# A change to a kernel

A Trainium2 kernel in Tile for eight cores. Each change is traced through the code before it is run; then its result is given, and at the end why.

## The inputs

From the reference program:

~~~python
kernel_name = 'mk_hybrid_d1_jaxref_r8_0e3858'
~~~

The reference program's inputs, by name, type and shape, before any split over the cores:

~~~text
L0_attn_a_hidden_states: bfloat16 [4, 1024, 128]
L0_attn_a_Wq: bfloat16 [128, 128]
L0_attn_a_bq: bfloat16 [128]
L0_attn_a_Wk: bfloat16 [128, 128]
L0_attn_a_bk: bfloat16 [128]
L0_attn_a_Wv: bfloat16 [128, 128]
L0_attn_a_bv: bfloat16 [128]
L0_attn_a_Wo: bfloat16 [128, 128]
L0_attn_a_bo: bfloat16 [128]
L0_attn_b_Wq: bfloat16 [128, 128]
L0_attn_b_bq: bfloat16 [128]
L0_attn_b_Wk: bfloat16 [128, 128]
L0_attn_b_bk: bfloat16 [128]
L0_attn_b_Wv: bfloat16 [128, 128]
L0_attn_b_bv: bfloat16 [128]
L0_attn_b_Wo: bfloat16 [128, 128]
L0_attn_b_bo: bfloat16 [128]
L0_ffn_gate_w: bfloat16 [32, 128]
L0_ffn_gate_bias: bfloat16 [32]
L0_ffn_expert_gate: bfloat16 [32, 64, 128]
L0_ffn_expert_up: bfloat16 [32, 64, 128]
L0_ffn_expert_down: bfloat16 [32, 128, 64]
L0_ffn_shared_gate: bfloat16 [128, 128]
L0_ffn_shared_up: bfloat16 [128, 128]
L0_ffn_shared_down: bfloat16 [128, 128]
~~~

## The kernel

This version passes the check below.

~~~python
from contextlib import ExitStack
import numpy as np
import ml_dtypes
import concourse.bass as bass
import concourse.tile as tile
from concourse import mybir
from concourse.libnrt import (
    PhysicalAddress,
    get_dma_mask_from_physical,
    logical_to_physical_core_id,
)
from concourse.kernels.custom_comms.operand import DstId, remote_transfer
F32 = mybir.dt.float32
F32R = mybir.dt.float32r
BF16 = mybir.dt.bfloat16
F16 = mybir.dt.float16
I32 = mybir.dt.int32
ACT = mybir.ActivationFunctionType
ALU = mybir.AluOpType
AX = mybir.AxisListType
NC = 8
S, E = 1024, 128
OWN = 512
LH, RH = 25, 9
NK = LH + OWN + RH
QB = 86
NB = 6
SCALE = 8.0 ** -0.5
NEG = -1e30
def input_shard_spec():
    return {"L0_attn_a_hidden_states": (("core_a", "core_b"), None, None)}
def _block(b):
    nq = min(QB, OWN - QB * b)
    return nq, nq + LH + RH
def _mask_table():
    m = np.zeros((2, QB, NB, 128), np.float32)
    for hf in range(2):
        for b in range(NB):
            nq, nk = _block(b)
            i = hf * OWN + QB * b + np.arange(nq)[:, None]
            j = hf * OWN + QB * b - LH + np.arange(nk)[None, :]
            cs = i // 10 * 10
            ce = np.minimum(cs + 10, S)
            ok = ((j >= cs) & (j < ce)) | ((j >= i - 25) & (j < cs))
            ok &= (j >= 0) & (j < S)
            m[hf, :nq, b, :nk] = np.where(ok, 0.0, NEG)
    return m.reshape(2, QB, NB * 128).astype(ml_dtypes.bfloat16)
def _const_f32():
    c = np.zeros((128, 144), np.float32)
    c[:, :128] = np.eye(128)
    for j in range(4):
        c[:, 128 + j] = ((np.arange(128) // 8) % 4 == j) * SCALE
    c[:, 132:140] = -0.5
    return c
def kernel(tc, ins, outs):
    nc = tc.nc
    out = outs[0]
    g = lambda k: ins["L0_" + k]
    V, A, P, T = nc.vector, nc.scalar, nc.gpsimd, nc.tensor
    pid = nc.partition_id()
    hf = pid % 2
    x_in = g("attn_a_hidden_states")
    mask_d = nc.inline_tensor(_mask_table(), name="mask_tab")
    cf_d = nc.inline_tensor(_const_f32(), name="const_f32")
    id_d = nc.inline_tensor(np.eye(128).astype(ml_dtypes.bfloat16), name="ident_b16")
    with (
        nc.allow_low_precision(reason="fp16/bf16 operands with fp32 accumulation"),
        nc.allow_non_contiguous_dma(reason="small bias loads"),
        tc.tile_pool(name="const", bufs=1) as cp,
        tc.tile_pool(name="work", bufs=2) as wp,
        tc.tile_pool(name="big", bufs=1) as bp,
        tc.tile_pool(name="dram", bufs=2, space=bass.MemoryType.DRAM) as dp,
        tc.tile_pool(name="ps_s", bufs=2, space=bass.MemoryType.PSUM) as pss,
        tc.tile_pool(name="ps_m", bufs=2, space=bass.MemoryType.PSUM) as psm,
        tc.tile_pool(name="ps_a", bufs=2, space=bass.MemoryType.PSUM) as psa,
        ExitStack() as ctx,
    ):
        xs = bp.tile([128, OWN], F16, name="xs")
        xr = bp.tile([128, OWN], F16, name="xr")
        gas = [bp.tile([128, 8, 2, E], BF16, name=f"ga{hx}") for hx in range(2)]
        xo = cp.tile([128, 4, E], BF16, name="xo")
        nc.sync.dma_start(
            out=xo[:],
            in_=x_in[0, bass.ds(hf * OWN, OWN), :].rearrange("(t p) e -> p t e", p=128),
        )
        xh = cp.tile([LH + RH, E], BF16, name="xh")
        nc.sync.dma_start(out=xh[0:LH], in_=x_in[0, OWN - LH:OWN, :])
        nc.sync.dma_start(out=xh[LH:LH + RH], in_=x_in[0, OWN:OWN + RH, :])
        cf = cp.tile([128, 144], F32, name="cf")
        nc.scalar.dma_start(out=cf[:], in_=cf_d[:, :])
        ident = cf[:, 0:128]
        hms = cf[:, 128:132]
        nhalf = cf[:, 132:140]
        idb = cp.tile([128, 128], BF16, name="idb")
        nc.scalar.dma_start(out=idb[:], in_=id_d[:, :])
        wT, wn = {}, {}
        small = ("attn_a_Wq", "attn_a_Wk", "attn_a_Wv", "attn_a_Wo",
                 "attn_b_Wq", "attn_b_Wk", "attn_b_Wv", "attn_b_Wo",
                 "ffn_shared_gate", "ffn_shared_up", "ffn_shared_down", "ffn_gate_w")
        for i, k in enumerate(small):
            w = cp.tile([g(k).shape[0], 128], BF16, name=k + "_n")
            (nc.scalar if i < 3 else nc.gpsimd).dma_start(out=w[:], in_=g(k)[:, :])
            wn[k] = w
        dperm = dp.tile([16, 128, 2, 64], BF16, name="dperm")
        for s in range(2):
            nc.sync.dma_start(
                out=dperm[:, :, s], in_=g("ffn_expert_down").rearrange("(e s) h i -> s e h i", s=2)[s])
        egT = cp.tile([128, 16, 128], BF16, name="egT")
        nc.sync.dma_start_transpose(
            egT[:].rearrange("p e i -> p (e i)"), g("ffn_expert_gate").rearrange("e i h -> (e i) h"))
        euT = cp.tile([128, 16, 128], BF16, name="euT")
        nc.sync.dma_start_transpose(
            euT[:].rearrange("p e i -> p (e i)"), g("ffn_expert_up").rearrange("e i h -> (e i) h"))
        edT = cp.tile([128, 16, 128], BF16, name="edT")
        nc.sync.dma_start_transpose(
            edT[:].rearrange("p e h -> p (e h)"), dperm[:].rearrange("e h s i -> (e h) (s i)"))
        def transpose_w(keys, dts):
            ps = psm.tile([128, 512], F32, name="m")
            pb = ps[:].bitcast(BF16)
            for i, k in enumerate(keys):
                n = g(k).shape[0]
                T.transpose(pb[:, 128 * i:128 * i + n], wn[k][:], idb[:n, :n])
            for i, (k, dt) in enumerate(zip(keys, dts)):
                n = g(k).shape[0]
                w = cp.tile([128, n], dt, name=k)
                V.tensor_copy(w[:], pb[:, 128 * i:128 * i + n])
                wT[k] = w
        mk = cp.tile([QB, NB, 128], BF16, name="mk")
        nc.scalar.dma_start(
            out=mk[:],
            in_=mask_d[bass.ds(hf, 1), :, :].rearrange("o q (b k) -> (o q) b k", b=NB))
        bcol_b = cp.tile([128, 4], BF16, name="bcol_b")
        for i, k in enumerate(("attn_a_bq", "attn_a_bv", "attn_b_bq", "attn_b_bk")):
            nc.scalar.dma_start(out=bcol_b[:, i:i + 1], in_=g(k)[:].unsqueeze(1))
        bcol = cp.tile([128, 4], F32, name="bcol")
        P.tensor_copy(bcol[:], bcol_b[:])
        brow = cp.tile([128, 3, 128], BF16, name="brow")
        for i, k in enumerate(("attn_a_bo", "attn_b_bo", "attn_b_bv")):
            nc.scalar.dma_start(out=brow[:, i], in_=g(k)[:].unsqueeze(0).to_broadcast([128, 128]))
        gb_b = cp.tile([128, 32], BF16, name="gb_b")
        nc.scalar.dma_start(out=gb_b[:], in_=g("ffn_gate_bias")[:].unsqueeze(0).to_broadcast([128, 32]))
        transpose_w(small[0:4], [F32] * 4)
        transpose_w(small[4:], [BF16] * 3 + [F32] + [BF16] * 3 + [F32])
        sgT, suT, sdT, gw = (wT["ffn_" + k] for k in ("shared_gate", "shared_up", "shared_down", "gate_w"))
        def layernorm(dst, src, n, t):
            st = wp.tile([128, 4, 6], F32, name="ln_st")
            mv = wp.tile([128, 4, 2], F32, name="ln_mv")
            rs = wp.tile([128, 4], F32, name="ln_rs")
            for i in range(t):
                V.bn_stats(st[:n, i], src[:n, i])
            for i in range(t):
                V.bn_aggr(mv[:n, i], st[:n, i])
            P.tensor_scalar(rs[:n, :t], mv[:n, :t, 1], 1e-5, 1.0, ALU.add, ALU.mult)
            rr = wp.tile([128, 4], F32, name="ln_rr")
            P.tensor_tensor(rr[:n, :t], rs[:n, :t], nhalf[:n, :t], ALU.pow)
            for i in range(t):
                V.tensor_scalar(dst[:n, i], src[:n, i], mv[:n, i, 0:1], rr[:n, i:i + 1],
                                ALU.subtract, ALU.mult)
        xl = bp.tile([128, 4, E], F32, name="xl_a")
        layernorm(xl, xo, 128, 4)
        xlh = bp.tile([128, 1, E], F32, name="xl_h")
        layernorm(xlh, xh[:].unsqueeze(1), LH + RH, 1)
        xT = bp.tile([128, NK], F32, name="xT_a")
        ps = psm.tile([128, 512], F32, name="m")
        for t in range(4):
            T.transpose(ps[:, 128 * t:128 * t + 128], xl[:, t], ident)
        V.tensor_copy(xT[:, LH:LH + OWN], ps[:])
        ps = psm.tile([128, 512], F32, name="m")
        T.transpose(ps[:, 0:LH + RH], xlh[:LH + RH, 0], ident[:LH + RH, :LH + RH])
        V.tensor_copy(xT[:, 0:LH], ps[:, 0:LH])
        V.tensor_copy(xT[:, LH + OWN:], ps[:, LH:LH + RH])
        qm = bp.tile([128, 4, OWN], F32, name="qm_a")
        ps = psm.tile([128, 512], F32, name="m")
        T.matmul(ps[:], lhsT=wT["attn_a_Wq"][:], rhs=xT[:, LH:LH + OWN], start=True, stop=True)
        for j in range(4):
            V.tensor_scalar(qm[:, j], ps[:], bcol[:, 0:1], hms[:, j:j + 1], ALU.add, ALU.mult)
        kT = bp.tile([128, NK], F32, name="kT_a")
        ps = psm.tile([128, 512], F32, name="m")
        T.matmul(ps[:], lhsT=wT["attn_a_Wk"][:], rhs=xT[:, 0:512], start=True, stop=True)
        A.copy(kT[:, 0:512], ps[:])
        ps = psm.tile([128, 512], F32, name="m")
        T.matmul(ps[:, 0:NK - 512], lhsT=wT["attn_a_Wk"][:], rhs=xT[:, 512:], start=True, stop=True)
        A.copy(kT[:, 512:], ps[:, 0:NK - 512])
        oT = bp.tile([128, OWN], F32, name="oT_a")
        for b in range(NB):
            nq, nk = _block(b)
            q0 = QB * b
            psv = psa.tile([128, 512], F32, name="a")
            T.matmul(psv[:nk, 0:128], lhsT=xT[:, q0:q0 + nk], rhs=wT["attn_a_Wv"][:], start=True, stop=True)
            vb = wp.tile([128, 16, 10], F32R, name="vb")
            V.tensor_copy(vb[:nk, :, 0:8], psv[:nk, 0:128].rearrange("p (h d) -> p h d", d=8))
            V.tensor_scalar(vb[:nk, :, 8:10], psv[:nk, 0:32].rearrange("p (h d) -> p h d", d=2),
                            0.0, 1.0, ALU.mult, ALU.add)
            pe = wp.tile([128, 4, 4 * QB], F32R, name="pe")
            for gp in range(2):
                sc = pss.tile([128, 2, 512], F32, name="s")
                for j in range(4):
                    for i in range(2):
                        r = 32 * (2 * gp + i)
                        T.matmul(sc[:nk, i, j * nq:(j + 1) * nq],
                                 lhsT=kT[r:r + 32, q0:q0 + nk], rhs=qm[r:r + 32, j, q0:q0 + nq],
                                 start=(j == 0), stop=False, skip_group_check=True)
                for i in range(2):
                    T.matmul(sc[:nk, i, 0:4 * nq], lhsT=mk[:nq, b, 0:nk],
                             rhs=idb[:nq, 0:nq].unsqueeze(1).to_broadcast([nq, 4, nq]),
                             start=False, stop=True, skip_group_check=True)
                A.activation(pe[:nk, 2 * gp:2 * gp + 2, 0:4 * nq], sc[:nk, :, 0:4 * nq], ACT.Exp)
            acc = psa.tile([128, 512], F32, name="a")
            for h in range(16):
                T.matmul(acc[:nq, h * 10:h * 10 + 10],
                         lhsT=pe[:nk, h // 4, (h % 4) * nq:(h % 4 + 1) * nq], rhs=vb[:nk, h, :],
                         start=True, stop=True, skip_group_check=True)
            av = acc[:nq, 0:160].rearrange("p (h d) -> p h d", d=10)
            rc = wp.tile([128, 16, 1], F32, name="rc")
            V.reciprocal(rc[:nq], av[:, :, 8:9])
            o = wp.tile([128, 16, 8], F32, name="o_a")
            V.tensor_tensor(o[:nq], av[:, :, 0:8], rc[:nq].to_broadcast([nq, 16, 8]), ALU.mult)
            pt = psm.tile([128, 512], F32, name="m")
            T.transpose(pt[:, 0:nq], o[:nq].rearrange("p h d -> p (h d)"), ident[:nq, :nq])
            V.tensor_scalar(oT[:, q0:q0 + nq], pt[:, 0:nq], bcol[:, 1:2], None, ALU.add)
        xb = bp.tile([128, 4, E], F32, name="xb")
        P.tensor_tensor(xb[:], xo[:], brow[:, 0:1].to_broadcast([128, 4, 128]), ALU.add)
        x1 = bp.tile([128, 4, E], F32, name="x1")
        for t in range(4):
            ps = psm.tile([128, 512], F32, name="m")
            T.matmul(ps[:, 0:128], lhsT=oT[:, 128 * t:128 * t + 128], rhs=wT["attn_a_Wo"][:],
                     start=True, stop=True)
            V.tensor_tensor(x1[:, t], ps[:, 0:128], xb[:, t], ALU.add)
        cc = ctx.enter_context(tc.collective(
            replica_groups=[list(range(NC))], sems=3, shared_outs=[xr[:], gas[0][:], gas[1][:]]))
        def moe(xin, hx, dst):
            src = xin[:, 2 * hx:2 * hx + 2]
            xl = wp.tile([128, 2, E], F32, name="xl_m")
            layernorm(xl, src, 128, 2)
            ps = psm.tile([128, 512], F32, name="m")
            for t in range(2):
                T.transpose(ps[:, 128 * t:128 * t + 128], xl[:, t], ident)
            xT32 = wp.tile([128, 256], F32, name="xT32")
            V.tensor_copy(xT32[:], ps[:, 0:256])
            xT16 = wp.tile([128, 256], F16, name="xT16")
            A.copy(xT16[:], ps[:, 0:256])
            pl = psm.tile([128, 512], F32, name="m")
            for t in range(2):
                T.matmul(pl[:, 32 * t:32 * t + 32], lhsT=xT32[:, 128 * t:128 * t + 128], rhs=gw[:],
                         start=True, stop=True, skip_group_check=True)
            sco = wp.tile([128, 2, 32], F32, name="sco")
            A.activation(sco[:].rearrange("p t e -> p (t e)"), pl[:, 0:64], ACT.Tanh, scale=0.5)
            V.tensor_scalar(sco[:], sco[:], 0.5, 0.5, ALU.mult, ALU.add)
            ch = wp.tile([128, 2, 32], F32, name="ch")
            V.tensor_tensor(ch[:], sco[:], gb_b[:].unsqueeze(1).to_broadcast([128, 2, 32]), ALU.add)
            mx = wp.tile([128, 2, 4, 8], F32, name="mx")
            for t in range(2):
                for gr in range(4):
                    V.max(mx[:, t, gr], ch[:, t, 8 * gr:8 * gr + 8])
            gs = wp.tile([128, 2, 8], F32, name="gs")
            V.memset(gs[:], -3e38)
            V.tensor_tensor(gs[:, :, 0:4].unsqueeze(3), mx[:, :, :, 0:1], mx[:, :, :, 1:2], ALU.add)
            gm = wp.tile([128, 2, 8], F32, name="gm")
            for t in range(2):
                V.max(gm[:, t], gs[:, t])
            sel = wp.tile([128, 2, 4], F32, name="sel")
            V.tensor_tensor(sel[:], gs[:, :, 0:4], gm[:, :, 1:2].to_broadcast([128, 2, 4]), ALU.is_ge)
            mkd = wp.tile([128, 2, 32], F32, name="mkd")
            V.tensor_tensor(mkd[:].rearrange("p t (g e) -> p (t g) e", g=4),
                            ch[:].rearrange("p t (g e) -> p (t g) e", g=4),
                            sel[:].rearrange("p t g -> p (t g)").unsqueeze(2).to_broadcast([128, 8, 8]),
                            ALU.mult)
            m8 = wp.tile([128, 2, 8], F32, name="m8")
            rep = wp.tile([128, 2, 32], F32, name="rep")
            for t in range(2):
                V.max(m8[:, t], mkd[:, t])
                V.match_replace(rep[:, t], m8[:, t], mkd[:, t], -1e30)
            wk = wp.tile([128, 2, 32], F32, name="wk")
            V.tensor_tensor(wk[:], mkd[:], rep[:], ALU.not_equal)
            V.tensor_tensor(wk[:], wk[:], sco[:], ALU.mult)
            sm = wp.tile([128, 2], F32, name="sm")
            V.tensor_reduce(sm[:], wk[:], axis=AX.X, op=ALU.add)
            V.tensor_scalar(sm[:], sm[:], 1e-20, 0.4, ALU.add, ALU.mult)
            V.reciprocal(sm[:], sm[:])
            pw = psm.tile([128, 512], F32, name="m")
            for t in range(2):
                V.tensor_scalar(wk[:, t], wk[:, t], sm[:, t:t + 1], None, ALU.mult)
                T.transpose(pw[0:32, 128 * t:128 * t + 128], wk[:, t], ident)
            wTs = wp.tile([32, 256], F16, name="wTs")
            V.tensor_copy(wTs[:], pw[0:32, 0:256])
            wd = dp.tile([32, 256], F16, name="wd")
            nc.sync.dma_start(out=wd[:], in_=wTs[:])
            wB = wp.tile([128, 16, 256], F16, name="wB")
            for s in range(2):
                nc.sync.dma_start(
                    out=wB[64 * s:64 * s + 64],
                    in_=wd[:].rearrange('(e s) t -> s e t', s=2)[s].unsqueeze(0).to_broadcast([64, 16, 256]))
            H = wp.tile([128, 17, 256], F16, name="H")
            for pp in range(9):
                sc = pss.tile([128, 2, 512], F32, name="s")
                n = 2 if pp < 8 else 1
                for k, (we, ws) in enumerate(((egT, sgT), (euT, suT))):
                    for i in range(n):
                        lhsT = we[:, 2 * pp + i] if pp < 8 else ws[:]
                        T.matmul(sc[:, k, 256 * i:256 * i + 256], lhsT=lhsT, rhs=xT16[:],
                                 start=True, stop=True, skip_group_check=True)
                a = wp.tile([128, 512], F16, name="silu")
                A.activation(a[:, 0:256 * n], sc[:, 0, 0:256 * n], ACT.Silu)
                if pp < 8:
                    hu = wp.tile([128, 512], F16, name="hu")
                    V.tensor_tensor(hu[:], a[:], sc[:, 1], ALU.mult)
                    eng = P if pp % 2 == 0 else V
                    eng.tensor_tensor(H[:, 2 * pp:2 * pp + 2].rearrange("p a b -> p (a b)"), hu[:],
                                      wB[:, 2 * pp:2 * pp + 2].rearrange("p a b -> p (a b)"), ALU.mult)
                else:
                    V.tensor_tensor(H[:, 16], a[:, 0:256], sc[:, 1, 0:256], ALU.mult)
            for t in range(2):
                acc = psa.tile([128, 512], F32, name="a")
                for pr in (16, *range(16)):
                    T.matmul(acc[:, 0:128], lhsT=H[:, pr, 128 * t:128 * t + 128],
                             rhs=(edT[:, pr] if pr < 16 else sdT[:]), start=(pr == 16), stop=(pr == 15))
                V.tensor_tensor(dst[:, t], acc[:, 0:128], src[:, t], ALU.add)
        x2 = bp.tile([128, 4, E], F32, name="x2")
        for hx in range(2):
            moe(x1, hx, x2[:, 2 * hx:2 * hx + 2])
        xT3 = bp.tile([128, 2, OWN], F16, name="xT3")
        for hx in range(2):
            xl = wp.tile([128, 2, E], F32, name="xl_m")
            layernorm(xl, x2[:, 2 * hx:2 * hx + 2], 128, 2)
            ps = psm.tile([128, 512], F32, name="m")
            for t in range(2):
                T.transpose(ps[:, 128 * t:128 * t + 128], xl[:, t], ident)
            V.tensor_copy(xT3[:, 0, 256 * hx:256 * hx + 256], ps[:, 0:256])
        V.tensor_copy(xs[:], xT3[:, 0])
        for arm in tc.SwitchCoreId([mybir.EngineType.Pool], n=256):
            dst = logical_to_physical_core_id(arm.logical ^ 1, arm.node_id_4, trn_type="TRN2")
            pa = PhysicalAddress.from_phys(dst)
            mask = get_dma_mask_from_physical(arm.pa.phys, dst)
            cc.remote_dma_fused([remote_transfer(
                dst_ids=[DstId(rid=pa.rid, pnc=pa.pnc)], dma_engine_mask=mask,
                remote_sem=cc.sems[0].sem, src=xs[:], dst=xr[:])])
            cc.wait_inc(cc.sems[0], bin(mask).count("1"), acquire=[xr[:]])
        qb = bp.tile([128, 4, OWN], F16, name="qm_b")
        ps = psm.tile([128, 512], F32, name="m")
        T.matmul(ps[:], lhsT=wT["attn_b_Wq"][:], rhs=xT3[:, 0], start=True, stop=True)
        for j in range(4):
            V.tensor_scalar(qb[:, j], ps[:], bcol[:, 2:3], hms[:, j:j + 1], ALU.add, ALU.mult)
        kb = bp.tile([128, 2, OWN], F16, name="kT_b")
        vp = bp.tile([128, 8, 4, 160], F16, name="vp")
        P.memset(vp[:].rearrange("p a b c -> p (a b c)"), 0.0)
        for src_i, xsrc in ((0, xs), (1, xr)):
            ps = psm.tile([128, 512], F32, name="m")
            T.matmul(ps[:], lhsT=wT["attn_b_Wk"][:], rhs=xsrc[:], start=True, stop=True)
            V.tensor_scalar(kb[:, src_i], ps[:], bcol[:, 3:4], None, ALU.add)
            for t in range(4):
                ps = psm.tile([128, 512], F32, name="m")
                T.matmul(ps[:, 0:128], lhsT=xsrc[:, 128 * t:128 * t + 128], rhs=wT["attn_b_Wv"][:],
                         start=True, stop=True)
                V.tensor_tensor(
                    vp[:, 4 * src_i + t].rearrange("p g (j c) -> p g j c", c=40)[:, :, :, 0:8],
                    ps[:, 0:128].rearrange("p (g j d) -> p g j d", g=4, j=4),
                    brow[:, 2].rearrange("p (g j d) -> p g j d", g=4, j=4), ALU.add)
        x2b = bp.tile([128, 4, E], F32, name="x2b")
        P.tensor_tensor(x2b[:], x2[:], brow[:, 1:2].to_broadcast([128, 4, 128]), ALU.add)
        x3 = bp.tile([128, 4, E], F32, name="x3")
        for qh in range(2):
            qs = slice(256 * qh, 256 * qh + 256)
            oacc = psa.tile([128, 512], F32, name="a")
            for kt in range(8):
                si, t = kt // 4, kt % 4
                e = wp.tile([128, 4, 2, 2, 256], BF16, name="e")
                dn = psm.tile([128, 512], F32, name="m")
                for u in range(4):
                    gp, jj = u % 2, u // 2
                    sc = pss.tile([128, 2, 512], F32, name="s")
                    for jx in range(2):
                        for i in range(2):
                            r = 32 * (2 * gp + i)
                            T.matmul(sc[:, i, 256 * jx:256 * jx + 256],
                                     lhsT=kb[r:r + 32, si, 128 * t:128 * t + 128],
                                     rhs=qb[r:r + 32, 2 * jj + jx, qs],
                                     start=True, stop=True, skip_group_check=True)
                    A.activation(e[:, u].rearrange("p i j q -> p i (j q)"), sc[:], ACT.Exp)
                    for i in range(2):
                        for jx in range(2):
                            T.matmul(dn[:, 0:256], lhsT=idb[:], rhs=e[:, u, i, jx],
                                     start=(u == 0 and i == 0 and jx == 0), stop=(u == 3 and i == 1 and jx == 1))
                rcp = wp.tile([128, 256], BF16, name="rcp")
                V.reciprocal(rcp[:], dn[:, 0:256])
                pn = wp.tile([128, 4, 4, 256], F16, name="pn")
                for u in range(4):
                    eng = P if u == 3 else V
                    eng.tensor_tensor(pn[:, u], e[:, u].rearrange("p i j q -> p (i j) q"),
                                      rcp[:].unsqueeze(1).to_broadcast([128, 4, 256]), ALU.mult)
                for u in range(4):
                    gp, jj = u % 2, u // 2
                    for jx in range(2):
                        for i in range(2):
                            gg, j = 2 * gp + i, 2 * jj + jx
                            T.matmul(oacc[32 * gg:32 * gg + 32, 0:256],
                                     lhsT=vp[:, kt, gg, 32 * j:32 * j + 32], rhs=pn[:, u, 2 * i + jx],
                                     start=(kt == 0 and j == 0), stop=(kt == 7 and j == 3),
                                     skip_group_check=True)
            ob = wp.tile([128, 256], F32, name="ob")
            V.tensor_copy(ob[:], oacc[:, 0:256])
            for t in range(2):
                ps = psm.tile([128, 512], F32, name="m")
                T.matmul(ps[:, 0:128], lhsT=ob[:, 128 * t:128 * t + 128], rhs=wT["attn_b_Wo"][:],
                         start=True, stop=True)
                V.tensor_tensor(x3[:, 2 * qh + t], ps[:, 0:128], x2b[:, 2 * qh + t], ALU.add)
        ov = out.rearrange("b (c t p) e -> p (b c) t e", c=2, p=128)
        for hx in range(2):
            y = bp.tile([128, 2, E], BF16, name=f"y{hx}")
            moe(x3, hx, y)
            ga = gas[hx]
            inc = cc.remote_dma_broadcast_einops(ga[:], y[:], remote_sem=cc.sems[1 + hx],
                                                 repeat="R p t e -> S p R t e")
            cc.wait_inc(cc.sems[1 + hx], inc, acquire=[ga[:]])
            for t in range(2):
                nc.sync.dma_start(out=ov[:, :, 2 * hx + t, :], in_=ga[:, :, t, :])
~~~

## The check

Each version is built for the chip and then run in the instruction-level simulator with its race detector on. The run must end, and the outputs must be finite and agree with the reference within bounds. A version can fail by a data race, a semaphore race, a deadlock, NaN or inf, wrong values, a read of memory that it has not written, or a refusal by the build. The simulator fills memory that was never written with NaN and refuses most reads of bytes that still belong to an earlier tile. Tile gives a tile its slot at its first write; tiles of one tag take their slots in the order in which the code first writes them, while other ready work may be reordered; a deadlock over slots is found when the kernel is built.

## Change 1, to the kernel above

~~~diff
--- before.py
+++ after.py
@@ -69,10 +69,11 @@
         tc.tile_pool(name="const", bufs=1) as cp,
         tc.tile_pool(name="work", bufs=2) as wp,
         tc.tile_pool(name="big", bufs=1) as bp,
+        tc.tile_pool(name="rot3", bufs=3) as rp,
         tc.tile_pool(name="dram", bufs=2, space=bass.MemoryType.DRAM) as dp,
-        tc.tile_pool(name="ps_s", bufs=2, space=bass.MemoryType.PSUM) as pss,
-        tc.tile_pool(name="ps_m", bufs=2, space=bass.MemoryType.PSUM) as psm,
-        tc.tile_pool(name="ps_a", bufs=2, space=bass.MemoryType.PSUM) as psa,
+        tc.tile_pool(name="ps_s", bufs=3, space=bass.MemoryType.PSUM) as pss,
+        tc.tile_pool(name="ps_m", bufs=1, space=bass.MemoryType.PSUM) as psm,
+        tc.tile_pool(name="ps_a", bufs=1, space=bass.MemoryType.PSUM) as psa,
         ExitStack() as ctx,
     ):
         xs = bp.tile([128, OWN], F16, name="xs")
@@ -343,66 +344,86 @@
         kb = bp.tile([128, 2, OWN], F16, name="kT_b")
         vp = bp.tile([128, 8, 4, 160], F16, name="vp")
         P.memset(vp[:].rearrange("p a b c -> p (a b c)"), 0.0)
-        for src_i, xsrc in ((0, xs), (1, xr)):
-            ps = psm.tile([128, 512], F32, name="m")
-            T.matmul(ps[:], lhsT=wT["attn_b_Wk"][:], rhs=xsrc[:], start=True, stop=True)
-            V.tensor_scalar(kb[:, src_i], ps[:], bcol[:, 3:4], None, ALU.add)
-            for t in range(4):
-                ps = psm.tile([128, 512], F32, name="m")
-                T.matmul(ps[:, 0:128], lhsT=xsrc[:, 128 * t:128 * t + 128], rhs=wT["attn_b_Wv"][:],
-                         start=True, stop=True)
-                V.tensor_tensor(
-                    vp[:, 4 * src_i + t].rearrange("p g (j c) -> p g j c", c=40)[:, :, :, 0:8],
-                    ps[:, 0:128].rearrange("p (g j d) -> p g j d", g=4, j=4),
-                    brow[:, 2].rearrange("p (g j d) -> p g j d", g=4, j=4), ALU.add)
         x2b = bp.tile([128, 4, E], F32, name="x2b")
         P.tensor_tensor(x2b[:], x2[:], brow[:, 1:2].to_broadcast([128, 4, 128]), ALU.add)
+        def kv(si, xsrc):
+            ps = pss.tile([128, 2, 512], F32, name="s")
+            T.matmul(ps[:, 0], lhsT=wT["attn_b_Wk"][:], rhs=xsrc[:], start=True, stop=True)
+            for t in range(4):
+                T.matmul(ps[:, 1, 128 * t:128 * t + 128], lhsT=xsrc[:, 128 * t:128 * t + 128],
+                         rhs=wT["attn_b_Wv"][:], start=True, stop=True, skip_group_check=True)
+            V.tensor_scalar(kb[:, si], ps[:, 0], bcol[:, 3:4], None, ALU.add)
+            for t in range(4):
+                V.tensor_tensor(
+                    vp[:, 4 * si + t].rearrange("p g (j c) -> p g j c", c=40)[:, :, :, 0:8],
+                    ps[:, 1, 128 * t:128 * t + 128].rearrange("p (g j d) -> p g j d", g=4, j=4),
+                    brow[:, 2].rearrange("p (g j d) -> p g j d", g=4, j=4), ALU.add)
+        units = [(qh, kt) for qh in range(2) for kt in range(8)]
+        NU = len(units)
+        es, ss, dns, pns, oaccs = {}, {}, {}, {}, {}
         x3 = bp.tile([128, 4, E], F32, name="x3")
-        for qh in range(2):
-            qs = slice(256 * qh, 256 * qh + 256)
-            oacc = psa.tile([128, 512], F32, name="a")
-            for kt in range(8):
-                si, t = kt // 4, kt % 4
-                e = wp.tile([128, 4, 2, 2, 256], BF16, name="e")
-                dn = psm.tile([128, 512], F32, name="m")
-                for u in range(4):
-                    gp, jj = u % 2, u // 2
-                    sc = pss.tile([128, 2, 512], F32, name="s")
-                    for jx in range(2):
-                        for i in range(2):
-                            r = 32 * (2 * gp + i)
-                            T.matmul(sc[:, i, 256 * jx:256 * jx + 256],
-                                     lhsT=kb[r:r + 32, si, 128 * t:128 * t + 128],
-                                     rhs=qb[r:r + 32, 2 * jj + jx, qs],
-                                     start=True, stop=True, skip_group_check=True)
-                    A.activation(e[:, u].rearrange("p i j q -> p i (j q)"), sc[:], ACT.Exp)
-                    for i in range(2):
-                        for jx in range(2):
-                            T.matmul(dn[:, 0:256], lhsT=idb[:], rhs=e[:, u, i, jx],
-                                     start=(u == 0 and i == 0 and jx == 0), stop=(u == 3 and i == 1 and jx == 1))
-                rcp = wp.tile([128, 256], BF16, name="rcp")
-                V.reciprocal(rcp[:], dn[:, 0:256])
-                pn = wp.tile([128, 4, 4, 256], F16, name="pn")
+        def qk(m):
+            qh, kt = units[m // 2]
+            p, si, t = m % 2, kt // 4, kt % 4
+            if p == 0:
+                es[m // 2] = rp.tile([128, 2, 2, 2, 2, 256], BF16, name="e")
+            sc = [pss.tile([128, 2, 512], F32, name="s") for _ in range(2)]
+            for jx in range(2):
+                for gg in range(4):
+                    T.matmul(sc[gg // 2][:, gg % 2, 256 * jx:256 * jx + 256],
+                             lhsT=kb[32 * gg:32 * gg + 32, si, 128 * t:128 * t + 128],
+                             rhs=qb[32 * gg:32 * gg + 32, 2 * p + jx, 256 * qh:256 * qh + 256],
+                             start=True, stop=True, skip_group_check=True)
+            for gp in range(2):
+                A.activation(es[m // 2][:, p, gp].rearrange("p i j q -> p i (j q)"), sc[gp][:], ACT.Exp)
+        def den(m):
+            n, p = m // 2, m % 2
+            if p == 0:
+                dns[n] = psm.tile([128, 512], F32, name="m")
+            for i in range(8):
+                gp, gi, jx = i // 4, i // 2 % 2, i % 2
+                T.matmul(dns[n][:, 0:256], lhsT=idb[:], rhs=es[n][:, p, gp, gi, jx],
+                         start=(p == 0 and i == 0), stop=(p == 1 and i == 7))
+            if p == 1:
+                rcp = rp.tile([128, 256], BF16, name="rcp")
+                V.reciprocal(rcp[:], dns[n][:, 0:256])
+                pns[n] = rp.tile([128, 2, 2, 2, 2, 256], F16, name="pn")
                 for u in range(4):
                     eng = P if u == 3 else V
-                    eng.tensor_tensor(pn[:, u], e[:, u].rearrange("p i j q -> p (i j) q"),
+                    eng.tensor_tensor(pns[n][:, u // 2, u % 2].rearrange("p i j q -> p (i j) q"),
+                                      es[n][:, u // 2, u % 2].rearrange("p i j q -> p (i j) q"),
                                       rcp[:].unsqueeze(1).to_broadcast([128, 4, 256]), ALU.mult)
-                for u in range(4):
-                    gp, jj = u % 2, u // 2
-                    for jx in range(2):
-                        for i in range(2):
-                            gg, j = 2 * gp + i, 2 * jj + jx
-                            T.matmul(oacc[32 * gg:32 * gg + 32, 0:256],
-                                     lhsT=vp[:, kt, gg, 32 * j:32 * j + 32], rhs=pn[:, u, 2 * i + jx],
-                                     start=(kt == 0 and j == 0), stop=(kt == 7 and j == 3),
-                                     skip_group_check=True)
-            ob = wp.tile([128, 256], F32, name="ob")
-            V.tensor_copy(ob[:], oacc[:, 0:256])
-            for t in range(2):
-                ps = psm.tile([128, 512], F32, name="m")
-                T.matmul(ps[:, 0:128], lhsT=ob[:, 128 * t:128 * t + 128], rhs=wT["attn_b_Wo"][:],
-                         start=True, stop=True)
-                V.tensor_tensor(x3[:, 2 * qh + t], ps[:, 0:128], x2b[:, 2 * qh + t], ALU.add)
+        def pv(n):
+            qh, kt = units[n]
+            if kt == 0:
+                oaccs[qh] = psa.tile([128, 512], F32, name="a")
+            for j in range(4):
+                for gg in range(4):
+                    T.matmul(oaccs[qh][32 * gg:32 * gg + 32, 0:256],
+                             lhsT=vp[:, kt, gg, 32 * j:32 * j + 32], rhs=pns[n][:, j // 2, gg // 2, gg % 2, j % 2],
+                             start=(kt == 0 and j == 0), stop=(kt == 7 and j == 3), skip_group_check=True)
+            if kt == 7:
+                ob = wp.tile([128, 256], F32, name="ob")
+                V.tensor_copy(ob[:], oaccs[qh][:, 0:256])
+                ps = psa.tile([128, 512], F32, name="a")
+                for t in range(2):
+                    T.matmul(ps[:, 128 * t:128 * t + 128], lhsT=ob[:, 128 * t:128 * t + 128],
+                             rhs=wT["attn_b_Wo"][:], start=True, stop=True, skip_group_check=True)
+                V.tensor_tensor(x3[:, 2 * qh:2 * qh + 2].rearrange("p t e -> p (t e)"), ps[:, 0:256],
+                                x2b[:, 2 * qh:2 * qh + 2].rearrange("p t e -> p (t e)"), ALU.add)
+        with tc.manual_schedule(engines={mybir.EngineType.PE}):
+            kv(0, xs)
+            qk(0)
+            for m in range(2 * NU):
+                if m == 6:
+                    kv(1, xr)
+                if m + 1 < 2 * NU:
+                    qk(m + 1)
+                den(m)
+                if m % 2 == 0 and m >= 4:
+                    pv(m // 2 - 2)
+            pv(NU - 2)
+            pv(NU - 1)
         ov = out.rearrange("b (c t p) e -> p (b c) t e", c=2, p=128)
         for hx in range(2):
             y = bp.tile([128, 2, E], BF16, name=f"y{hx}")
~~~

### Trace

1. Hunks in order.
 - Pools: a new SBUF pool `rot3` (`rp`) with three slots per tag. `ps_s` goes from 2 to 3 slots of two banks, `ps_m` from 2 to 1 slot, `ps_a` from 2 to 1.
 - The K/V projection becomes `kv(si, xsrc)` in one `"s"` tile, with `kb` and `vp` written as before.
 - The attention loop is split into `qk`, `den` and `pv` over 16 units and 32 half units. Tags are `"e"`, `"rcp"`, `"pn"` in `rp`, `"m"` for `dns`, and `"a"` for `oaccs` and the output projection.
 - `tc.manual_schedule(engines={PE})` fixes the order of the tensor engine.

2. Space. PSUM holds 3×2 + 1 + 1 = 8 banks, and the Trainium skill's "PSUM — Partial Sum Buffer" gives 8, so it is exactly full. For SBUF per partition, `e` is 4·2·2·256·2 = 8192 B, `pn` 8192 and `rcp` 512, now three times each: 50,688 B. The constants come to about 24,100 B. The work pool without these three is about 31,700 B twice, or 63,400 B. The big pool is about 57,000 B. The sum is about 195,000 B against about 208 KiB. It fits, with more than 5 KiB left.

3. Does one `"m"` slot lock the older code? In `moe`, `ps` is read by `V.tensor_copy(xT32...)` and `A.copy(xT16...)` before `pl` is first written. `pl` is read by the Tanh before `pw`. No tile needs a later `"m"` tile in order to be released. In `transpose_w` and the x1 loop each tile is filled, read and left. In block attention `pt` is drained by the `oT` add. No cycle.

4. One `"a"` slot: in the block loop `psv` is read by the two `vb` writes, then `acc` needs `vb` and takes the slot after those reads. `acc` is read by `reciprocal` and `tensor_tensor`, and only then comes the next `psv`. In `moe`, `acc` for t=0 is read by the add into `dst` before t=1. This is serial but without a cycle.

5. `kv(0, xs)`: the `"s"` tile has Wk in bank 0 and four 128-column V products in bank 1. Each of the four has `start=True`, which clears the written bits of that bank, not the data, and none accumulates. All five matmuls precede the vector reads in code, so a same-bank vector read is ordered after the PE writes. Every add has only one PSUM input. The slice `ps[:, 1, 128t:128t+128]` is the data of key tile t and goes to `vp[:, 4*si+t]`, as before.

6. Row tiles in `qk`. Could two row tiles write one bank together, which that PSUM page calls a collision? The output is `sc[gg // 2][:, gg % 2, 256*jx...]`: gg=0 uses tile 0 bank 0, gg=1 tile 0 bank 1, gg=2 tile 1 bank 0, gg=3 tile 1 bank 1. For jx=1 each bank meets the same gg again. A rotated slot can change its gg, but only after the Exp that read it, which itself waited for the matmuls. The index `gg % 2` closes this.

7. `"s"` rotation under the fixed PE order: `kv(0)` takes one slot and `qk(0)` two. `qk(1)` tile 0 waits for the vector reads of `kv(0)`. Those write `vp`, so they need Pool's `P.memset`, which may sit behind the receive of `xr`. That receive needs the peer's send, which needs the peer's `xs`, produced before this block. No cycle across cores. `qk(1)` tile 1 needs the Exp of `qk(0)` tile 0, already fed. In the middle, `qk(m+1)` needs only Exps of `qk(m)` and earlier.

8. `"e"` slots: `es[0..2]` fill three. `es[3]` is first written by the Exp of `qk(6)`, issued at m=5. It needs `es[0]` free, that is `den(0)`, `den(1)` and the four multiplies. Those need `rcp`, hence `den(1)`, issued at m=1. In general `es[n+3]` comes at m=2n+5 and `den(2n+1)` at m=2n+1. No PE instruction stands before what it needs.

9. `"pn"` slots: `pns[n]` is written from m=2n+1 and read by `pv(n)`. `pv(0)` is issued at m=4, `pv(1)` at m=6, and `pv(13)` at m=30. `pns[3]` wants slot 0 after `den(7)` at m=7; `pv(0)` was at m=4. The last, `pns[15]`, comes after m=31 and needs `pv(12)`, at m=28. `pv(14)` and `pv(15)` follow the loop, so all 16 run once.

10. `dns` in the single `"m"` slot: `den(2n)` starts with `p == 0 and i == 0`, and `den(2n+1)` ends the group. Between them PE runs `qk`, perhaps `pv` and `kv`, all in other banks; none uses tag `"m"`, so no `first_mm` clears these bits. `den(2n+2)` waits for `V.reciprocal` of unit n, which depends only on earlier PE work. The sum takes 8+8 = 16 heads, as before.

11. Remote half: does any reader of `kb[:, 1]` or `vp[:, 4..7]` come before `kv(1, xr)`? Unit 4 begins with `qk(8)`, issued at m=7; `kv(1)` stands at m=6, before `qk(7)`. `pv(4)` is at m=12. For qh=1, units 8 to 15 reuse both. `xr` is acquired by `cc.wait_inc(... acquire=[xr[:]])` earlier in the code. The write precedes the reads.

12. Index agreement: `es[n][:, p, gp, gi, jx]` comes from score bank `sc[gp][:, gi, 256jx:]` with `qb` index `2*p + jx`. The multiply maps u to `u // 2` (p) and `u % 2` (gp) on both sides. `pv` reads `[j // 2, gg // 2, gg % 2, j % 2]`, that is p, gp, gi and jx. `vp` uses head j of group gg. They match.

13. `oaccs`: at kt=0, j=0 each gg starts with its own 32-partition quadrant, so a clear reaches only that quadrant's bits. The four writers are column tiles with all 128 rows, which may share a bank. At kt=7 `ob` copies it out. The new `ps` on tag `"a"` takes the slot after that copy, two non-accumulating column ranges are written, and one add reads them. `pv(8)` begins `oaccs[1]` after that add. PE waits for the vector engine here, but that copy depends only on the preceding PV work.

14. Operands: `ob` and `attn_b_Wo` are both F32, `idb` and `e` BF16, `pn` and `vp` F16. Pool touches only SBUF (`pns`, `es`, `rcp`). The `x3` rearrange merges contiguous t and e. Names such as `es` and `pns` are filled before they are read. What `manual_schedule` does inside is not printed; nothing in the given order contradicts the dependencies.

15. Weighing: the riskiest new accesses are the accumulation of `dns` across two separated `den` calls and the late `kv(1, xr)`. The first is closed by the absence of any other `"m"` writer in the block, the second by `if m == 6: kv(1, xr)` ahead of `qk(8)`. The fixed PE order has no backward need on any slot. The forecast is a pass, with small doubt about the builder's handling of the manual order.

Verdict before the run: it passes the check (chance of passing: 87 in 100).

### Result

The version passed the check.

## Why change 1 passed

A near version deadlocked:

~~~text
concourse.bass_interp.DeadlockException: Deadlock detected!
Tile m_2207 (needed by I-2208, InstMatmult from kernel.py::410) is waiting for a slot of tag 'm' (without tag= or offset=, a tile's tag is its name) of pool 'ps_m' (bufs=1); all of that tag's slots are held by m_2180.
If the tiles on a line above must be live at the same time, raise bufs= for their tag or give some of them another tag.
Core 0, ins I-2209, InstMatmult from kernel.py::410 deadlocked waiting for instruction I-2208, InstMatmult from kernel.py::410 to start in instruction I-2209
[cut]
~~~

From that version to this one:

~~~diff
--- before.py
+++ after.py
@@ -406,5 +406,5 @@
                 ob = wp.tile([128, 256], F32, name="ob")
                 V.tensor_copy(ob[:], oaccs[qh][:, 0:256])
-                ps = psm.tile([128, 512], F32, name="m")
+                ps = psa.tile([128, 512], F32, name="a")
                 for t in range(2):
                     T.matmul(ps[:, 128 * t:128 * t + 128], lhsT=ob[:, 128 * t:128 * t + 128],
~~~

The easiest place to break was the output projection in `pv`. Unit 7 is reached at m=18 (18 // 2 - 2 = 7), after `den(18)`. That `den` opens `dns[9]` on tag `"m"`, and its group ends only in `den(19)`, one trip later in the fixed PE order.

The near version put the projection in `ps = psm.tile([128, 512], F32, name="m")`. With `ps_m` at `bufs=1`, the projection matmul needs the slot that `dns[9]` holds. `dns[9]` is released only after `den(19)` and its reciprocal, which stand behind that matmul. The message shows this: `m_2207` waits for tag `'m'`, held by `m_2180`. The diff's hunk starts at line 406, so `kernel.py::410` in the message is the `T.matmul` of this projection. The ids do not name the holder, but in the code only `dns[9]` can hold the slot there: the other projection, in `pv(15)`, runs with no `den` open.

The passing line is `ps = psa.tile([128, 512], F32, name="a")`. Its slot is held by `oaccs[0]`, whose last reader, `V.tensor_copy(ob[:], oaccs[qh][:, 0:256])`, needs only earlier PV matmuls. `oaccs[1]` first needs the slot in `pv(8)` at m=20, after the projection's matmuls in PE order and freed by the `x3` add. `pv(15)` runs after the loop with no `den` open.

The rule, from the message and the code: in a fixed engine order, a tile must not need a slot whose release depends on a later instruction of that order.

On a chip. No chip run of this version is shown, and a pass in the simulator leaves that open.

The trace in hindsight. Steps 10 and 13 decided it: between two `den` calls "none uses tag "m"", and the projection takes the `"a"` slot "after that copy". They did not name m=18, where the two would meet, but the reasons hold.

Step 7 is false in "`qk(m+1)` needs only Exps of `qk(m)` and earlier": `kv(1, xr)` at m=6 also takes an `"s"` tile, so with slots in rotation `qk(8)`, issued at m=7, needs the vector reads of that tile, and it reads `kb[:, 1]` as well. Both come from earlier PE work, so no cycle follows.

Step 7 is also wrong that `P.memset` "may sit behind the receive of `xr`". `cc.wait_inc` here only declares a count and holds no engine; later accesses of `xr` wait for it, and the memset touches only `vp`. Step 10 allows `kv` between the two `den` calls of a unit, but `kv(1, xr)` stands between `den(5)` and `den(6)`, with no group open. Neither slip changes the verdict.

The space sum recounts to 195,256 B. Step 14 left the inside of `manual_schedule` open; the pass settles that doubt for this order in the simulator.

To carry over. When a loop is software-pipelined under a fixed PE order and a pool has one slot, list which tile of each tag is still open at every call, above all at rare branches such as `kt == 7`, and check that no new tile there needs a slot freed only by later PE work.
